# A change to a kernel

A Trainium2 kernel in raw Bass. Each change is traced through the code before it is run; then its result is given, and at the end why.

## The inputs

The reference program's inputs, by name, type and shape:

~~~text
x: float32 [1250, 768]
src: int32 [20000]
dst: int32 [20000]
L0_gnn_W1: float32 [768, 768]
L0_gnn_a_src1: float32 [8, 96]
L0_gnn_a_dst1: float32 [8, 96]
L0_gnn_b1: float32 [768]
L0_gnn_W2: float32 [768, 768]
L0_gnn_a_src2: float32 [1, 768]
L0_gnn_a_dst2: float32 [1, 768]
L0_gnn_b2: float32 [768]
L0_ffn_Wg: float32 [768, 4]
L0_ffn_bg: float32 [4]
L0_ffn_We: float32 [4, 768, 8]
L0_ffn_be: float32 [4, 8]
L0_ffn_W1: float32 [4, 8, 768, 384]
L0_ffn_b1: float32 [4, 8, 384]
L0_ffn_W2: float32 [4, 8, 384, 768]
L0_ffn_b2: float32 [4, 8, 768]
~~~

## The kernel

This version passes the check below. Parts that the changes do not touch are left out, as marked.

~~~python
import concourse.bass as bass
from concourse import mybir
from contextlib import ExitStack
F32 = mybir.dt.float32
F32R = mybir.dt.float32r
BF16 = mybir.dt.bfloat16
I32 = mybir.dt.int32
I16 = mybir.dt.int16
U16 = mybir.dt.uint16
ALU = mybir.AluOpType
ACT = mybir.ActivationFunctionType
AX = mybir.AxisListType
P = 128
N = 1250
NT = -(-N // P)
NP = NT * P
TAIL = N - (NT - 1) * P
D = 768
# ... lines 19 to 25 stand in the diff
EG = 8
E = G * EG
RC = G + E
TW = D + E
ROWS = NP + P
KG = 2
KE = 4
PAIRS = N * KG * KE
GATE_MIN = 1e-6
MIN_TILES = 1
# ... lines 36 to 43 left out
PARTS = ((0, 512), (512, 512), (1024, 256))
# ... lines 45 to 49 left out
def node_features(nc, s, x, w1, edge_src, edge_dst, att1):
    with ExitStack() as ctx:
        def sb(name, shape, dt=F32):
            return ctx.enter_context(nc.sbuf_tensor(name, shape, dt))
# ... lines 54 to 68 left out
        edge_i = sb("edge_i", [P, 2, ET], I32)
        dst_hi = sb("dst_hi", [P, ET])
        tile_ids_i = sb("tile_ids_i", [P, 2], I32)
        tile_ids = sb("tile_ids", [P, 2])
        tile_rev = sb("tile_rev", [P, 2])
        block_i = sb("block_i", [P, NT], I32)
        block_lo = s.block_col
        block_hi = sb("block_hi", [P, NT])
        tmax = sb("tmax", [P, 2])
        tmin = sb("tmin", [P, 2])
        hit = sb("hit", [P, 2, NT])
        ge = sb("ge", [P, 2, NT])
        span = sb("span", [P, 2, 2 * NT])
# ... lines 82 to 87 stand in the diff
        x_in, w_in, e_in, a_in = sem("x_in"), sem("w_in"), sem("e_in"), sem("a_in")
        consts, dve_step, act_step = sem("consts"), sem("dve_step"), sem("act_step")
        edge_step, ranged = sem("edge_step"), sem("ranged")
        pe_edges, pe_w1t, w1t_kept = sem("pe_edges"), sem("pe_w1t"), sem("w1t_kept")
        diag_low = sem("diag_low")
        diag, pe_wa, wa_kept = sem("diag"), sem("pe_wa"), sem("wa_kept")
        sqrt_done, normed, pe_xt, xt_kept = sem("sqrt_done"), sem("normed"), sem("pe_xt"), sem("xt_kept")
        pe_al, al_kept, pe_alc, stored = sem("pe_al"), sem("al_kept"), sem("pe_alc"), sem("stored")
        split_hi = sem("split_hi")
        id_done, stat_done = sem("id_done"), sem("stat_done")
        with nc.Block() as block:
# ... lines 99 to 107 left out
            def _(pool):
# ... lines 109 to 112 left out
                nc.gpsimd.iota(s.column[:, :], [[1, NP]], base=0, channel_multiplier=0).then_inc(consts, 1)
# ... lines 114 to 118 left out
                for a in range(2):
                    nc.gpsimd.affine_select(out=att_low[:, a], compare_op=ALU.is_ge, fill=0.0,
                                            in_=att_col[:, a].unsqueeze(2).broadcast_to([P, KD, H1]),
# ... lines 122 to 129 left out
            def _(dve):
                step = [0]
                def then(ins):
                    step[0] += 1
                    ins.then_inc(dve_step, 1)
                    dve.wait_ge(dve_step, step[0])
# ... lines 136 to 138 left out
                nc.vector.tensor_copy(s.src_f[:, :], edge_i[:, 0])
                then(nc.vector.tensor_copy(s.dst_f[:, :], edge_i[:, 1]))
                nc.vector.tensor_scalar(dst_hi[:, :], s.dst_f[:, :], 0.0, 4.0 * NP, ALU.is_lt, ALU.mult)
# ... lines 142 to 146 left out
                nc.vector.tensor_scalar(tile_rev[:, :], tile_ids[:, :], -1.0, float(ET), ALU.mult, ALU.add)
                nc.vector.tensor_scalar(tile_ids[:, :], tile_ids[:, :], 1.0, None, ALU.add)
                nc.vector.tensor_tensor(dst_hi[:, :], dst_hi[:, :], s.dst_f[:, :],
                                        ALU.add).then_inc(edge_step, 1)
                dve.wait_ge(pe_edges, 1)
                rest = ET - P
# ... lines 153 to 165 left out
                    last = nc.vector.tensor_scalar(span[:, c, NT:2 * NT], hit[:, c], tile_rev[:, c:c + 1],
                                                   None, ALU.mult)
                last.then_inc(edge_step, 1)
                dve.wait_ge(pe_edges, 2)
                nc.vector.tensor_reduce(span_col[:, :], ps_m[0:2 * NT, 0:2 * P], AX.X,
                                        ALU.max).then_inc(edge_step, 1)
                dve.wait_ge(pe_edges, 3)
                then(nc.vector.tensor_scalar(span_row[:, :], ps_m[0:1, 0:2 * NT], 1.0, None, ALU.max))
                then(nc.vector.tensor_scalar(span_fix[:, 0:NT], ps_m[0:1, NT:2 * NT], -1.0, float(ET),
                                             ALU.mult, ALU.add))
# ... lines 176 to 183 stand in the diff
                                          ps_x[:, j % 2, :, 0:HALF]).then_inc(w1t_kept, 1)
                dve.wait_ge(x_in, 16)
                with dve.Fori(0, NT) as t:
                    for half in range(2):
                        nc.vector.bn_stats(stats[:, bass.ds(t, 1), half, :],
                                           xs[:, bass.ds(t, 1), half * HALF:(half + 1) * HALF]).then_inc(stat_done, 1)
                dve.wait_ge(stat_done, 2 * NT)
                for t in range(NT):
                    last = nc.vector.bn_aggr(mv[:, t, :], stats[:, t, :, :].rearrange("p a b -> p (a b)"))
# ... lines 193 to 200 left out
                with dve.Fori(0, NT // 2) as i:
# ... lines 202 to 214 left out
            def _(act):
                act.dma_start(w1_raw[:, :, :], w1.rearrange("(k p) c -> p k c", p=P)).then_inc(w_in, 16)
                act.sem_inc(xt_kept, 2)
                act.wait_ge(w_in, 16)
                for k in range(KD):
                    nc.scalar.activation(s.w1_hi[:, k, :], w1_raw[:, k, :], ACT.Copy).then_inc(split_hi, 1)
                act.wait_ge(pe_wa, 1)
                nc.scalar.activation(wa[:, :, :], ps_m[:, 0:KD * 16].rearrange("p (k c) -> p k c", c=16),
                                     ACT.Copy).then_inc(wa_kept, 1)
                act.wait_ge(stat_done, 2 * NT + 1)
                nc.scalar.activation(rstd[:, 0], veps[:, :], ACT.Sqrt).then_inc(sqrt_done, 1)
                with act.Fori(0, NT // 2) as i:
                    for u in range(2):
                        t = 2 * i + u
                        act.wait_ge(pe_xt, t + 1)
                        nc.scalar.activation(
                            s.x_t[:, bass.ds(t, 1), :, :].rearrange("p o (b k) n -> p (o b) (k n)", b=2),
                            ps_x[:, u, :, 0:HALF], ACT.Copy).then_inc(xt_kept, 1)
                for c, (at, width) in enumerate(PARTS):
                    act.wait_ge(pe_al, c + 1)
                    nc.scalar.activation(al_rows[:, at:at + width], ps_al[0:16, c, 0:width],
                                         ACT.Copy).then_inc(al_kept, 1)
            @block.tensor
            def _(pe):
                pe.wait_ge(consts, 4)
                pe.wait_ge(edge_step, 1)
                for c, src in enumerate((s.dst_f, dst_hi)):
                    nc.tensor.transpose(ps_m[:, 2 * c * P:(2 * c + 1) * P], src[:, 0:P], s.ident[:, :])
                    last = nc.tensor.transpose(ps_m[0:ET - P, (2 * c + 1) * P:(2 * c + 2) * P], src[:, P:ET],
# ... lines 244 to 268 left out
                with pe.Fori(0, NT // 2) as i:
# ... lines 270 to 279 left out
                for c, (at, width) in enumerate(PARTS):
                    for k in range(KD):
                        last = nc.tensor.matmul(ps_al[0:16, c, 0:width], wa[:, k, :],
                                                s.x_t[:, at // P:(at + width) // P, k, :],
                                                start=(k == 0), stop=(k == KD - 1))
                    last.then_inc(pe_al, 1)
                pe.wait_ge(al_kept, 3)
                for t in range(NT):
                    last = nc.tensor.transpose(ps_m[:, t * 16:(t + 1) * 16], al_rows[:, t * P:(t + 1) * P],
                                               s.ident[0:16, 0:16])
                last.then_inc(pe_alc, 1)
def transform_and_count(nc, s):
    with ExitStack() as ctx:
        def sb(name, shape, dt=F32):
# ... lines 294 to 308 stand in the diff
        ps_h = ctx.enter_context(nc.psum_tensor("ps_h", [P, 2, 512], F32))
        ps_c = ctx.enter_context(nc.psum_tensor("ps_c", [P, 3, 512], F32))
        ps_t = ctx.enter_context(nc.psum_tensor("ps_t", [P, 3, 512], F32))
        al_in, zeroed, ones_set = sem("al_in"), sem("zeroed"), sem("ones_set")
        xhi_made, xlo_made, h_summed, h_kept = sem("xhi_made"), sem("xlo_made"), sem("h_summed"), sem("h_kept")
        onehot_made, onehot_used, rel_made = sem("onehot_made"), sem("onehot_used"), sem("rel_made")
        counted, counts_kept, turned, turned_kept = sem("counted"), sem("counts_kept"), sem("turned"), sem("turned_kept")
        mask_made, maxed, best_kept = sem("mask_made"), sem("maxed"), sem("best_kept")
        mask_out = [sem("mask_out0"), sem("mask_out1")]
        with nc.Block() as block:
            @block.sync
            def _(sp):
                sp.dma_start(al_src[:, :, :].rearrange("p h n -> p (h n)"),
                             s.al_dram.ap()[0:H1, :].rearrange("(o h) n -> o (h n)", o=1)
                             .broadcast_to([P, H1 * NP])).then_inc(al_in, 16)
# ... lines 324 to 330 stand in the diff
                    sp.wait_ge(mask_out[u], 16 * (NT // 2))
            @block.gpsimd
            def _(pool):
                nc.gpsimd.memset(s.h_ext[:, :, :, C1:C1 + 1], 1.0).then_inc(ones_set, 1)
                with pool.Fori(0, NT // 2) as i:
                    for u in range(2):
                        t = 2 * i + u
                        pool.wait_ge(xhi_made, t + 1)
                        nc.gpsimd.tensor_tensor(
                            xt_lo[:, u, :], s.x_t[:, bass.ds(t, 1), :, :].rearrange("p o k n -> p (o k n)"),
                            xt_hi[:, u, :].bitcast(F32), ALU.subtract).then_inc(xlo_made, 1)
            @block.scalar
# ... lines 343 to 348 stand in the diff
                        act.wait_ge(h_kept, t + 2)
# ... lines 350 to 355 stand in the diff
                                s.h_ext[:, bass.ds(t, 1), 4 * half:4 * half + 4, 0:C1]
                                .rearrange("p o h c -> p (o h) c"),
# ... lines 358 to 405 stand in the diff
                            now = dve.snap(freed)
                            dve.wait_ge(al_in, 16)
                            dve.wait_ge(maxed, now)
                        nc.vector.tensor_tensor_reduce(
                            junk[:, h % 2, :], mask[:, u, :], al_src[:, h, :], 1.0,
                            2.0 * NOT_A_NEIGHBOUR, ALU.add, ALU.max, best[:, u, h:h + 1]).then_inc(maxed, 1)
                    dve.reg_add(freed, freed, 2)
                    dve.wait_ge(maxed, (t + 1) * H1)
# ... lines 414 to 424 stand in the diff
                pe.wait_ge(zeroed, 1)
                made = pe.alloc_register("made_pe")
                pe.reg_mov(made, 0)
# ... lines 428 to 435 stand in the diff
                                             start=True, stop=False)
# ... lines 437 to 446 stand in the diff
                            last = nc.tensor.matmul(ps_c[:, c, 0:width], zeros[:, 0:P], zeros[:, 0:width],
                                                    start=False, stop=True)
                        last.then_inc(counted, 1)
                        pe.wait_ge(xlo_made, t + 1)
                        pe.wait_ge(h_kept, t + 2)
                        for half in range(2):
                            at = half * HALF
                            for k in range(KD):
                                hi, lo = (w[:, u, k * P:(k + 1) * P] for w in (xt_hi, xt_lo))
                                for n, (a, b) in enumerate(((hi, s.w1_hi), (hi, s.w1_lo), (lo, s.w1_hi))):
                                    last = nc.tensor.matmul(ps_h[:, half, 0:HALF], a, b[:, k, at:at + HALF],
                                                            start=(k == 0 and n == 0),
                                                            stop=(k == KD - 1 and n == 2))
                        last.then_inc(h_summed, 1)
                        pe.wait_ge(counts_kept, t + 2)
                        pe.wait_ge(turned_kept, t + 1)
                        for b in range(NT):
                            last = nc.tensor.transpose(ps_t[:, b // 4, (b % 4) * P:(b % 4 + 1) * P],
                                                       counts[:, b * P:(b + 1) * P], s.ident[:, :])
                        last.then_inc(turned, 1)
def attend_by_head(nc, s, bias1):
    with ExitStack() as ctx:
        def sb(name, shape, dt=F32):
            return ctx.enter_context(nc.sbuf_tensor(name, shape, dt))
        def sem(name):
            return ctx.enter_context(nc.semaphore(name))
# ... lines 473 to 490 left out
        step, rel_made, rel_turned, rel_kept, rel_out = (sem("c_step"), sem("rel_made_2"), sem("rel_turned"),
                                                         sem("rel_kept"), sem("rel_out"))
# ... lines 493 to 502 left out
        with nc.Block() as block:
            @block.sync
            def _(sp):
# ... lines 506 to 510 left out
                def load_rows(h, u):
                    sp.dma_start(steep[:, u, :], s.rel_dram.ap()[bass.ds(h, 1), :].broadcast_to([P, NP])) \
                      .then_inc(rows_in[u], 16)
                    sp.dma_start(flat[:, u, :], s.rel_dram.ap()[bass.ds(h + H1, 1), :].broadcast_to([P, NP])) \
                      .then_inc(rows_in[u], 16)
                def reciprocal_sums(h, u):
# ... lines 517 to 525 left out
                    sp.dma_start(scale_t[:, u, 0:N], s.zi_dram.ap()[bass.ds(h, 1), :].broadcast_to([C1, N])) \
# ... lines 527 to 530 left out
                with sp.Fori(0, H1 // 2 - 1) as i:
# ... lines 532 to 541 left out
            def _(pool):
# ... lines 543 to 547 left out
                def then(ins):
                    ins.then_inc(pool_step, 1)
                    pool.reg_add(steps, steps, 1)
                    done = pool.snap(steps)
                    pool.wait_ge(bias_in, 16)
                    pool.wait_ge(pool_step, done)
# ... lines 554 to 569 left out
                pool.sem_inc(elued, 1)
# ... lines 571 to 573 left out
                with pool.Fori(0, H1 // 2 - 1) as i:
# ... lines 575 to 580 left out
            def _(act):
                act.wait_ge(rel_turned, 1)
                for c, (at, width) in enumerate(PARTS):
                    act.wait_ge(rel_turned, c + 1)
                    nc.scalar.activation(rel_rows[:, at:at + width], ps_r[0:16, 0:width],
                                         ACT.Copy).then_inc(rel_kept, 1)
                act.wait_ge(step, 1)
                def keep_out(h, u):
# ... lines 589 to 591 left out
                    nc.scalar.activation(out_t[:, u, 0:1024].rearrange("p (a n) -> p a n", a=2),
                                         ps_o[u][0:C1 + 1, 0:2, :], ACT.Copy)
                    nc.scalar.activation(out_t[:, u, 1024:N], ps_o[u][0:C1 + 1, 2, 0:WID[2]],
                                         ACT.Copy).then_inc(out_kept, 1)
# ... lines 596 to 598 left out
                def exps(h, i, u, first):
                    act.wait_ge(rows_in[u], 32 * i + 32)
                    for t in range(NT):
# ... lines 602 to 606 left out
                        if t == 2 and not first:
                            keep_out(h - 1, 1 - u)
                def head(h, i, u, first=False, second=False):
                    exps(h, i, u, first)
                    if not first and not second:
                        exp_negative(h - 2)
                head(0, 0, 0, first=True)
                head(1, 0, 1, second=True)
                with act.Fori(1, H1 // 2) as i:
# ... lines 616 to 621 left out
            def _(dve):
                n = [0]
                def then(ins):
                    n[0] += 1
                    ins.then_inc(rel_made, 1)
                    dve.wait_ge(rel_made, n[0])
# ... lines 628 to 636 left out
                dve.sem_inc(joined, 2)
# ... lines 638 to 643 left out
                def head(h, u, first=False):
                    for t in range(NT):
# ... lines 646 to 653 left out
                        if t == 6 and not first:
                            invert_sums(h - 1, 1 - u)
                head(0, 0, first=True)
                head(1, 1)
                with dve.Fori(1, H1 // 2) as i:
# ... lines 659 to 675 left out
            def _(pe):
                pe.sem_inc(mixed, 2)
                pe.wait_ge(step, 1)
                for c, (at, width) in enumerate(PARTS):
                    if c:
                        pe.wait_ge(rel_kept, c)
                    for t in range(at // P, (at + width) // P):
                        last = nc.tensor.transpose(ps_r[0:16, t * P - at:(t + 1) * P - at],
# ... lines 684 to 698 left out
                with pe.Fori(1, H1 // 2) as i:
                    for u in range(2):
                        head(2 * i + u, u)
def transform_again(nc, s, w2, att2):
    with ExitStack() as ctx:
        def sb(name, shape, dt=F32):
            return ctx.enter_context(nc.sbuf_tensor(name, shape, dt))
        def sem(name):
            return ctx.enter_context(nc.semaphore(name))
# ... lines 708 to 722 left out
        with nc.Block() as block:
            @block.sync
            def _(sp):
# ... lines 726 to 729 left out
                sp.dma_start(att[:, :, :].rearrange("p a d -> p (a d)"), att2.broadcast_to([P, 2 * D])) \
                  .then_inc(a_in, 16)
            @block.gpsimd
            def _(pool):
# ... lines 734 to 737 left out
                with pool.Fori(0, NT // 2) as i:
# ... lines 739 to 745 left out
            def _(act):
                def split_g(t, u):
                    nc.scalar.activation(g_hi[:, u], s.g_t[:, :, bass.ds(t * P, P)], ACT.Copy).then_inc(ghi_made, 1)
                split_g(0, 0)
                for k in range(H1):
                    act.wait_ge(w_in[k % RAW], 16 * (k // RAW + 1))
                    nc.scalar.activation(w2_hi[:, k, :], w2_raw[:, k % RAW, :], ACT.Copy).then_inc(w_hi, 1)
                act.sem_inc(h_hi, 2)
                split_g(1, 1)
                with act.Fori(0, NT // 2) as i:
                    for u in range(2):
                        t = 2 * i + u
                        act.wait_ge(summed, t + 1)
                        nc.scalar.activation(
                            s.h2_hi[:, bass.ds(t, 1), 0:D].rearrange("p o (b d) -> p (o b) d", b=2),
                            ps[u][:, :, 0:HALF], ACT.Copy).then_inc(h_hi, 1)
                        nc.scalar.activation(g_hi[:, u], s.g_t[:, :, bass.ds((t + 2) % NT * P, P)],
                                             ACT.Copy).then_inc(ghi_made, 1)
            @block.vector
            def _(dve):
# ... lines 766 to 770 left out
                dve.sem_inc(al_made, 2)
                with dve.Fori(0, NT // 2) as i:
# ... lines 773 to 789 left out
            def _(pe):
                with pe.Fori(0, NT // 2) as i:
                    for u in range(2):
# ... lines 793 to 795 left out
                        for half in range(2):
                            at = half * HALF
                            for k in range(H1):
# ... lines 799 to 801 left out
                                for n, (a, b) in enumerate(((hi, w2_hi), (hi, w2_lo), (lo, w2_hi))):
                                    last = nc.tensor.matmul(ps[u][:, half, 0:HALF], a, b[:, k, at:at + HALF],
# ... lines 804 to 806 left out
def attention_again(nc, s):
    with ExitStack() as ctx:
        def sb(name, shape, dt=F32):
            return ctx.enter_context(nc.sbuf_tensor(name, shape, dt))
        def sem(name):
            return ctx.enter_context(nc.semaphore(name))
# ... lines 813 to 833 left out
        with nc.Block() as block:
            @block.sync
            def _(sp):
# ... lines 837 to 840 left out
                sp.dma_start(al_src[:, :], s.al2_dram.ap()[0:1, :].broadcast_to([P, NP])).then_inc(al_in, 16)
# ... lines 842 to 847 left out
                for a in range(2):
                    sp.dma_start(rows[:, a, :], s.rel2_dram.ap()[a:a + 1, :].broadcast_to([P, NP])).then_inc(rows_in, 16)
            @block.tensor
            def _(pe):
                for src, waits, turned, kept in ((s.al2_col, None, al_turned, al_kept), (rel, 5, rel_turned, rel_kept)):
                    if waits:
                        pe.wait_ge(step, waits)
                    for c, (at, width) in enumerate(PARTS):
                        for t in range(at // P, (at + width) // P):
                            last = nc.tensor.transpose(ps[0:2, c, t * P - at:(t + 1) * P - at], src[:, t, :],
# ... lines 858 to 861 left out
            def _(act):
                for rows_to, turned, kept in ((al_rows, al_turned, al_kept), (rel_rows, rel_turned, rel_kept)):
                    for c, (at, width) in enumerate(PARTS):
                        act.wait_ge(turned, c + 1)
                        nc.scalar.activation(rows_to[:, at:at + width], ps[0:2, c, 0:width],
                                             ACT.Copy).then_inc(kept, 1)
# ... lines 868 to 878 left out
                def then(ins):
                    n[0] += 1
                    ins.then_inc(step, 1)
                    dve.wait_ge(step, n[0])
# ... lines 883 to 907 left out
def mix_and_route(nc, s, x, bias2, wg, we, bg, be):
    with ExitStack() as ctx:
        def sb(name, shape, dt=F32):
            return ctx.enter_context(nc.sbuf_tensor(name, shape, dt))
        def sem(name):
            return ctx.enter_context(nc.semaphore(name))
# ... lines 914 to 942 left out
        with nc.Block() as block:
            @block.sync
            def _(sp):
                sp.dma_start(b_row[:, :], bias2.broadcast_to([P, D])).then_inc(br_in, 16)
                sp.dma_start(br[:, 0:G], bg.broadcast_to([P, G])).then_inc(br_in, 16)
                sp.dma_start(br[:, G:RC], be.broadcast_to([P, E])).then_inc(br_in, 16)
# ... lines 949 to 959 left out
                with sp.Fori(0, NT // 2 - 1) as i:
# ... lines 961 to 971 left out
            def _(pool):
# ... lines 973 to 975 left out
                with pool.Fori(0, NT // 2) as i:
# ... lines 977 to 985 left out
            def _(act):
                def split(t, u):
                    nc.scalar.activation(p_hi[:, u], s.prob2[:, :, bass.ds(t * P, P)], ACT.Copy).then_inc(phi_made, 1)
                split(0, 0)
                split(1, 1)
                with act.Fori(0, NT // 2) as i:
                    for u in range(2):
                        t = 2 * i + u
                        act.wait_ge(mixed, t + 1)
                        nc.scalar.activation(p_hi[:, u], s.prob2[:, :, bass.ds((t + 2) % NT * P, P)],
                                             ACT.Copy).then_inc(phi_made, 1)
                        act.wait_ge(turned, t + 1)
                        nc.scalar.activation(xf_t[:, u].rearrange("p (b k) n -> p b (k n)", b=2),
                                             ps_x[:, :, 0:HALF], ACT.Copy).then_inc(xft_kept, 1)
            @block.vector
            def _(dve):
# ... lines 1002 to 1011 left out
                def then(ins):
                    ins.then_inc(stat, 1)
                    dve.reg_add(steps, steps, 1)
                    done = dve.snap(steps)
                    dve.wait_ge(br_in, 48)
                    dve.wait_ge(stat, done)
                def normalize(t, i, u, first=False):
# ... lines 1019 to 1023 left out
                    if not first:
# ... lines 1025 to 1037 left out
                    if not first:
# ... lines 1039 to 1049 left out
                for t in range(2):
                    normalize(t, 0, t, first=True)
                with dve.Fori(1, NT // 2) as i:
# ... lines 1053 to 1055 left out
            def _(pe):
                pe.wait_ge(wr_in, 16 * (1 + G))
                def mix(i, u, half, first=False):
                    if not first:
                        pe.wait_ge(x2_made, 2 * i)
                    at = half * W2H
                    for k in range(NT):
                        hi, lo = p_hi[:, u, k, :], p_lo[:, u, k, :]
                        for n, (a, b) in enumerate(((hi, s.h2_hi), (hi, s.h2_lo), (lo, s.h2_hi))):
                            last = nc.tensor.matmul(ps_o[u][:, half, 0:W2H], a, b[:, k, at:at + W2H],
# ... lines 1066 to 1069 left out
                def turn(t, u, first=False):
                    pe.wait_ge(xf_made, t + 1)
                    if not first:
# ... lines 1073 to 1077 left out
                def route(t, u, first=False):
                    pe.wait_ge(xft_kept, t + 1)
                    if not first:
# ... lines 1081 to 1085 left out
                def step(t, i, u, first=False, second=False):
                    pe.wait_ge(plo_made, t + 1)
                    mix(i, u, 0, first or second)
                    if not first:
                        turn(t - 1, 1 - u, second)
                    mix(i, u, 1, first or second)
                    if not first:
                        route(t - 1, 1 - u, second)
                step(0, 0, 0, first=True)
                step(1, 0, 1, second=True)
                with pe.Fori(1, NT // 2) as i:
# ... lines 1097 to 1100 left out
def plan_experts(nc, s):
    with ExitStack() as ctx:
        def sb(name, shape, dt=F32):
            return ctx.enter_context(nc.sbuf_tensor(name, shape, dt))
        def sem(name):
            return ctx.enter_context(nc.semaphore(name))
# ... lines 1107 to 1109 left out
        before = sb("before", [P, EG, EG])
# ... lines 1111 to 1135 left out
        place_i = sb("place_i", [P, 3, NT, E], I32)
# ... lines 1137 to 1144 left out
        lane_i = sb("lane_i", [P, 1], I32)
# ... lines 1146 to 1149 left out
        level_i = sb("level_i", [1, NT], I32)
# ... lines 1151 to 1155 left out
        ps_t = ctx.enter_context(nc.psum_tensor("ps_gates_t", [P, 3, 512], F32))
# ... lines 1157 to 1162 left out
        with nc.Block() as block:
# ... lines 1164 to 1188 left out
            def _(act):
# ... lines 1190 to 1192 left out
                for c, (at, width) in enumerate(PARTS):
                    act.wait_ge(turned, c + 1)
                    nc.scalar.activation(s.gates_t[:, at:at + width], ps_t[0:E, c, 0:width],
                                         ACT.Copy).then_inc(kept, 1)
                act.wait_ge(started, 1)
                with act.Fori(0, E // 2) as i:
                    for u in range(2):
                        e = 2 * i + u
                        start = act.value_load(s.starts[0:1, bass.ds(e, 1)], min_val=LEAD, max_val=LIST - NT)
                        act.wait_ge(listed, e + 3)
                        nc.scalar.activation(list_part[:, :, bass.ds(start, NT)],
                                             ps_l[u][:, 0:2 * NT].rearrange("p (b a) -> p b a", b=2),
                                             ACT.Copy).then_inc(list_read, 1)
                        act.wait_ge(list_read, e + 1)
            @block.vector
            def _(dve):
                n = [0]
                def then(ins):
                    n[0] += 1
                    ins.then_inc(step, 1)
                    dve.wait_ge(step, n[0])
# ... lines 1214 to 1217 left out
                nc.vector.tensor_copy(lane_b[:, :], s.column[:, 0:P])
# ... lines 1219 to 1222 left out
                nc.vector.tensor_tensor(weight[:, :, :], el, peak[:, :].unsqueeze(2).broadcast_to([P, NT * G, EG]),
                                        ALU.subtract)
                nc.vector.tensor_tensor(g_weight[:, :, :], gl, g_peak[:, :].unsqueeze(2).broadcast_to([P, NT, G]),
                                        ALU.subtract).then_inc(shifted, 1)
                wide = [P, NT * G, EG, EG]
                nc.vector.tensor_tensor(ahead[:, :, :, :], el.unsqueeze(2).broadcast_to(wide),
                                        el.unsqueeze(3).broadcast_to(wide), ALU.is_gt)
                nc.vector.tensor_tensor(tied[:, :, :, :], el.unsqueeze(2).broadcast_to(wide),
                                        el.unsqueeze(3).broadcast_to(wide), ALU.is_equal)
                g_wide = [P, NT, G, G]
                nc.vector.tensor_tensor(g_ahead[:, :, :, :], gl.unsqueeze(2).broadcast_to(g_wide),
                                        gl.unsqueeze(3).broadcast_to(g_wide), ALU.is_gt)
                then(nc.vector.tensor_tensor(g_tied[:, :, :, :], gl.unsqueeze(2).broadcast_to(g_wide),
                                             gl.unsqueeze(3).broadcast_to(g_wide), ALU.is_equal))
                nc.vector.tensor_tensor(tied[:, :, :, :], tied[:, :, :, :],
                                        before_b[:, :, :].unsqueeze(1).broadcast_to(wide), ALU.mult)
                then(nc.vector.tensor_tensor(g_tied[:, :, :, :], g_tied[:, :, :, :],
                                             before_b[:, 0:G, 0:G].unsqueeze(1).broadcast_to(g_wide), ALU.mult))
# ... lines 1241 to 1246 left out
                all_g = g_sel[:, :, :].rearrange("p t g -> p (t g)").unsqueeze(2).broadcast_to([P, NT * G, EG])
# ... lines 1248 to 1266 left out
                nc.vector.tensor_tensor(weight[:, :, :], weight[:, :, :],
                                        total[:, :].unsqueeze(2).broadcast_to([P, NT * G, EG]), ALU.mult)
                then(nc.vector.tensor_tensor(g_weight[:, :, :], g_weight[:, :, :],
                                             g_total[:, :].unsqueeze(2).broadcast_to([P, NT, G]), ALU.mult))
# ... lines 1271 to 1274 left out
                all_g = g_weight[:, :, :].rearrange("p t g -> p (t g)").unsqueeze(2).broadcast_to([P, NT * G, EG])
# ... lines 1276 to 1280 left out
                nc.vector.tensor_scalar(place_i[:, 1], place_i[:, 0], 7, None, ALU.arith_shift_right)
# ... lines 1282 to 1287 left out
                then(nc.vector.tensor_tensor(
                    in_tile[:, :, :, :].rearrange("p t e a -> p (t e) a"),
                    tile_at[:, :, :].rearrange("p t e -> p (t e)").unsqueeze(2).broadcast_to([P, NT * E, NT]),
                    tile_bf[:, :].unsqueeze(1).broadcast_to([P, NT * E, NT]), ALU.is_equal))
# ... lines 1292 to 1296 left out
                nc.vector.tensor_tensor(over[:, :, :], ps_n[0:1, 0:E].unsqueeze(2).broadcast_to([1, E, NT]),
                                        level[:, :].unsqueeze(1).broadcast_to([1, E, NT]), ALU.is_gt)
# ... lines 1299 to 1311 left out
                def match(e, u):
                    wide = [P, NT, P]
                    nc.vector.tensor_tensor(one_row[:, u], lane_b[:, :].unsqueeze(1).broadcast_to(wide),
                                            row_b[:, :, bass.ds(e, 1)].broadcast_to(wide),
                                            ALU.is_equal).then_inc(rows_made, 1)
                with dve.Fori(0, E // 2) as i:
# ... lines 1318 to 1326 left out
                then(nc.vector.tensor_scalar(padding[:, :], list_f[:, :], 0.0, None, ALU.is_equal))
# ... lines 1328 to 1331 left out
            def _(pe):
# ... lines 1333 to 1340 left out
                for c, (at, width) in enumerate(PARTS):
                    for t in range(at // P, (at + width) // P):
                        last = nc.tensor.transpose(ps_t[0:E, c, t * P - at:(t + 1) * P - at], gates[:, t, :],
# ... lines 1344 to 1346 left out
                pe.sem_inc(listed, 2)
                def list_expert(e, u, first=False):
                    pe.wait_ge(rows_made, e + 1)
                    if not first:
# ... lines 1351 to 1357 left out
                for u in range(2):
                    list_expert(u, u, first=True)
                with pe.Fori(1, E // 2) as i:
                    for u in range(2):
                        list_expert(2 * i + u, u)
def run_experts(nc, s, w1, b1, w2):
    with ExitStack() as ctx:
        def sb(name, shape, dt=F32):
            return ctx.enter_context(nc.sbuf_tensor(name, shape, dt))
        def sem(name):
            return ctx.enter_context(nc.semaphore(name))
        ROW = KD * HID
        PIECE = ROW // 3
# ... lines 1371 to 1376 left out
        index = sb("index", [P, 1], I32)
        to_index = sb("to_index", [P, 1], I32)
# ... lines 1379 to 1387 left out
        ps_t = ctx.enter_context(nc.psum_tensor("ps_ht", [P, 512], F32))
# ... lines 1389 to 1396 left out
        def tiles_of(eng, e):
            return eng.value_load(s.tiles[0:1, bass.ds(e, 1)], min_val=MIN_TILES, max_val=NT)
        def over_tiles(eng, name, tile):
# ... lines 1400 to 1405 left out
            def expert(e, start=False, last=False):
                one(e, True, start, last)
                tiles = tiles_of(eng, e)
                with eng.If(tiles > 1):
                    with eng.Fori(1, tiles):
                        one(e, False)
            expert(0, start=True)
            with eng.Fori(1, E - 1) as e:
# ... lines 1414 to 1416 left out
        with nc.Block() as block:
            @block.sync
            def _(sp):
                def load(e, u):
# ... lines 1421 to 1425 left out
                    sp.dma_start(b1_all[:, bass.ds(e % RING, 1), :].rearrange("p o m -> p (o m)"),
                                 b1[bass.ds(e, 1), :].broadcast_to([P, HID])).then_inc(b1_in, 16)
# ... lines 1428 to 1434 left out
                with sp.Fori(1, E // 2) as i:
# ... lines 1436 to 1443 left out
            def _(pool):
# ... lines 1445 to 1473 left out
                pool.sem_inc(ready, 1)
# ... lines 1475 to 1483 left out
            def _(act):
                def split(raw, hi, piece, u, made):
                    at = piece * PIECE
                    nc.scalar.activation(hi[:, u, at:at + PIECE], raw[:, u, at:at + PIECE],
                                         ACT.Copy).then_inc(made, 1)
                def split_x(k):
                    act.wait_ge(turned, k + 1)
                    nc.scalar.activation(xt_hi[:, :, :].rearrange("p (b k) n -> p b (k n)", b=2),
                                         ps_x[:, :, 0:HALF], ACT.Copy).then_inc(x_hi_made, 1)
                def weights(e, which):
                    raw, hi, arrived, made = ((raw1, w1_hi, w1_in, w1_hi_made), (raw2, w2_hi, w2_in, w2_hi_made))[which]
                    act.wait_ge(arrived, 16 * e + 16)
                    for piece in range(3):
                        at = piece * PIECE
                        u = bass.ds(e % 2, 1)
                        nc.scalar.activation(hi[:, u, at:at + PIECE], raw[:, u, at:at + PIECE],
                                             ACT.Copy).then_inc(made, 1)
                def tile(k, e, head, start, last):
# ... lines 1502 to 1509 left out
                    nc.scalar.activation(ht_hi[:, :, :].rearrange("p k n -> p (k n)"), ps_t[:, 0:HID],
                                         ACT.Copy).then_inc(h_hi_made, 1)
# ... lines 1512 to 1518 left out
            def _(dve):
# ... lines 1520 to 1525 left out
                def weights(e, which):
                    raw, hi, lo, halved, made = ((raw1, w1_hi, w1_lo, w1_hi_made, w1_lo_made),
                                                 (raw2, w2_hi, w2_lo, w2_hi_made, w2_lo_made))[which]
                    for piece in range(3):
                        at = piece * PIECE
                        u = bass.ds(e % 2, 1)
                        dve.wait_ge(halved, 3 * e + piece + 1)
                        nc.vector.tensor_tensor(lo[:, u, at:at + PIECE], raw[:, u, at:at + PIECE],
                                                hi[:, u, at:at + PIECE].bitcast(F32),
# ... lines 1535 to 1542 left out
                def tile(k, e, head, start, last):
# ... lines 1544 to 1557 left out
                    nc.vector.tensor_tensor(ht_lo[:, :, :].rearrange("p k n -> p (k n)"), ps_t[:, 0:HID],
# ... lines 1559 to 1564 left out
                dve.sem_inc(y_made, 1)
# ... lines 1566 to 1571 left out
            def _(pe):
# ... lines 1573 to 1578 left out
                def down(k, u):
                    pe.wait_ge(h_lo_made, k)
                    pe.wait_ge(y_made, k + 1)
                    for half in range(2):
                        for c in range(KH):
                            at = c * D + half * HALF
                            hi, lo = ht_hi[:, c, :], ht_lo[:, c, :]
                            for n, (a, b) in enumerate(((hi, w2_hi), (hi, w2_lo), (lo, w2_hi))):
                                last = nc.tensor.matmul(ps_y[:, half, 0:HALF], a,
                                                        b[:, bass.ds(u, 1), at:at + HALF]
# ... lines 1589 to 1592 left out
                def tile(k, e, head, start, last):
# ... lines 1594 to 1598 left out
                    for c in range(KD):
                        hi, lo = xt_hi[:, c, :], xt_lo[:, c, :]
                        for n, (a, b) in enumerate(((hi, w1_hi), (hi, w1_lo), (lo, w1_hi))):
# ... lines 1602 to 1616 left out
                    for c in range(KH):
                        last_t = nc.tensor.transpose(ps_t[:, c * P:(c + 1) * P], h_act[:, c * P:(c + 1) * P],
# ... lines 1619 to 1623 left out
def finish(nc, s, b2, out):
    with ExitStack() as ctx:
        def sb(name, shape, dt=F32):
            return ctx.enter_context(nc.sbuf_tensor(name, shape, dt))
        def sem(name):
            return ctx.enter_context(nc.semaphore(name))
# ... lines 1630 to 1665 left out
def program(nc, x, edge_src, edge_dst, w1, att1, bias1, w2, att2, bias2, wg, we, bg, be, ew1, eb1, ew2, eb2, out):
    s = Shared()
    s.early = []
    with ExitStack() as ctx:
        def sb(name, shape, dt=F32, where=ctx, side="left"):
            return where.enter_context(nc.sbuf_tensor(name, shape, dt, side=side))
# ... lines 1672 to 1682 left out
        s.column = sb("column", [P, NP], I16)
# ... lines 1684 to 1688 left out
        with ExitStack() as layer1:
            with ExitStack() as inputs1:
                s.ranges = sb("ranges", [1, 2 * NT], I32, where=inputs1)
                s.block_col = sb("block_col", [P, NT], where=inputs1)
                s.src_f = sb("src_f", [P, ET], where=inputs1)
                s.dst_f = sb("dst_f", [P, ET], where=inputs1)
# ... lines 1695 to 1714 left out
        with ExitStack() as routing:
            s.tiles = sb("tiles", [1, E], I32, where=routing)
            s.starts = sb("starts", [1, E], I32, where=routing)
            s.list_i = sb("list_i", [P, LIST], I32, where=routing)
# ... lines 1719 to 1722 left out
def kernel(**inputs):
# ... lines 1724 to 1726 left out
    def edges(ends):
        padded = np.full(ET * P, -1, np.int32)
        padded[:EDGES] = ends
        return padded.reshape(ET, P).T
# ... lines 1731 to 1735 left out
    x = np.zeros((NP, D), np.float32)
# ... lines 1737 to 1764 left out
~~~

## The check

Each version is built for the chip and then run in the instruction-level simulator with its race detector on. The run must end, and the outputs must be finite and agree with the reference within bounds. A version can fail by a data race, a semaphore race, a deadlock, NaN or inf, wrong values, a read of memory that it has not written, or a refusal by the build. The simulator fills memory that was never written with NaN and refuses most reads of bytes that still belong to an earlier tile.

## Change 1, to the kernel above

~~~diff
--- before.py
+++ after.py
@@ -19,7 +19,8 @@
 KD = D // P
 HALF = D // 2
 EDGES = 20000
-ET = -(-EDGES // P)
+EP = -(-EDGES // (2 * P))
+ET = 2 * EP
 H1 = 8
 C1 = D // H1
 G = 4
@@ -82,6 +83,7 @@
         span_col = sb("span_col", [2 * NT, 1])
         span_row = sb("span_row", [1, 2 * NT])
         span_fix = sb("span_fix", [1, 2 * NT])
+        span_i = sb("span_i", [1, 2 * NT], I32)
         ps_x = ctx.enter_context(nc.psum_tensor("ps_x", [P, 2, 2, 512], F32))
         ps_al = ctx.enter_context(nc.psum_tensor("ps_al", [P, 3, 512], F32))
         ps_m = ctx.enter_context(nc.psum_tensor("ps_m", [P, 512], F32))
@@ -176,8 +178,9 @@
                 then(nc.vector.tensor_scalar(span_fix[:, NT:2 * NT], span_row[:, 0:NT], -1.0, None, ALU.add))
                 then(nc.vector.tensor_tensor(span_fix[:, 0:NT], span_fix[:, 0:NT], span_fix[:, NT:2 * NT],
                                              ALU.min))
-                nc.vector.tensor_copy(s.ranges[:, 0:NT], span_fix[:, 0:NT])
-                nc.vector.tensor_copy(s.ranges[:, NT:2 * NT], span_row[:, 0:NT])
+                nc.vector.tensor_copy(span_i[:, 0:NT], span_fix[:, 0:NT])
+                then(nc.vector.tensor_scalar(span_i[:, NT:2 * NT], span_row[:, 0:NT], 1.0, None, ALU.add))
+                nc.vector.tensor_scalar(s.ranges[:, :], span_i[:, :], 1, None, ALU.arith_shift_right)
                 for j in range(KD):
                     dve.wait_ge(pe_w1t, j + 1)
                     nc.vector.tensor_copy(w1_t[:, j, :].rearrange("p (b d) -> p b d", b=2),
@@ -294,15 +297,15 @@
             return ctx.enter_context(nc.sbuf_tensor(name, shape, dt))
         def sem(name):
             return ctx.enter_context(nc.semaphore(name))
-        HOTS = 4
+        HOTS = 2
         al_src = sb("al_src", [P, H1, NP])
         xt_hi = sb("xt_hi", [P, 2, D], F32R)
         xt_lo = sb("xt_lo", [P, 2, D], F32R)
         counts = sb("counts", [P, NP])
         mask = sb("mask", [P, 2, NP], BF16)
         junk = sb("junk", [P, 2, NP], BF16)
-        one_src = sb("one_src", [P, HOTS, NP], BF16)
-        one_dst = sb("one_dst", [P, HOTS, P], BF16)
+        one_src = sb("one_src", [P, HOTS, 2, NP], BF16)
+        one_dst = sb("one_dst", [P, HOTS, 2, P], BF16)
         dst_rel = sb("dst_rel", [P, ET])
         zeros = sb("zeros", [P, 512], BF16)
         best = sb("best", [P, 2, H1])
@@ -324,7 +327,7 @@
                 with sp.Fori(0, NT // 2) as i:
                     for u in range(2):
                         t = 2 * i + u
-                        sp.wait_ge(mask_made, t + 1)
+                        sp.wait_ge(mask_made, t + 2)
                         sp.dma_start(s.mask_dram.ap()[bass.ds(t, 1), :, :].rearrange("o p n -> (o p) n"),
                                      mask[:, u, :]).then_inc(mask_out[u], 16)
                 for u in range(2):
@@ -343,6 +346,7 @@
             def _(act):
                 act.sem_inc(h_kept, 2)
                 act.sem_inc(turned_kept, 1)
+                act.sem_inc(counts_kept, 1)
                 with act.Fori(0, NT // 2) as i:
                     for u in range(2):
                         t = 2 * i + u
@@ -350,6 +354,12 @@
                         nc.scalar.activation(
                             xt_hi[:, u, :], s.x_t[:, bass.ds(t, 1), :, :].rearrange("p o k n -> p (o k n)"),
                             ACT.Copy).then_inc(xhi_made, 1)
+                        act.wait_ge(counted, t + 1)
+                        act.wait_ge(mask_made, t + 1)
+                        act.wait_ge(turned_kept, t + 1)
+                        nc.scalar.activation(counts[:, 0:1024], ps_c[:, 0:2, :].rearrange("p a n -> p (a n)"),
+                                             ACT.Copy)
+                        nc.scalar.activation(counts[:, 1024:NP], ps_c[:, 2, 0:256], ACT.Copy).then_inc(counts_kept, 1)
                         act.wait_ge(h_summed, t + 1)
                         for half in range(2):
                             last = nc.scalar.activation(
@@ -358,48 +368,46 @@
                                 ps_h[:, half, 0:HALF].rearrange("p (h c) -> p h c", c=C1), ACT.Copy)
                         last.then_inc(h_kept, 1)
                         act.wait_ge(turned, t + 1)
-                        last = nc.scalar.activation(
+                        nc.scalar.activation(
                             s.count[:, 0:8, bass.ds(t * P, P)],
                             ps_t[:, 0:2, :].rearrange("p a (b n) -> p (a b) n", n=P), ACT.Copy)
-                        last = nc.scalar.activation(
+                        nc.scalar.activation(
                             s.count[:, 8:NT, bass.ds(t * P, P)],
-                            ps_t[:, 2, 0:2 * P].rearrange("p (b n) -> p b n", n=P), ACT.Copy)
-                        last.then_inc(turned_kept, 1)
+                            ps_t[:, 2, 0:2 * P].rearrange("p (b n) -> p b n", n=P),
+                            ACT.Copy).then_inc(turned_kept, 1)
             @block.vector
             def _(dve):
                 nc.vector.memset(zeros[:, :], 0.0).then_inc(zeroed, 1)
-                dve.sem_inc(counts_kept, 1)
+                dve.sem_inc(mask_made, 1)
                 made = dve.alloc_register("made_dve")
                 dve.reg_mov(made, 0)
                 freed = dve.alloc_register("freed")
                 dve.reg_mov(freed, 0)
-                def block_of(t, i, u, first_pair=False):
-                    nc.vector.tensor_scalar(dst_rel[:, :], s.dst_f[:, :],
-                                            s.block_col[:, bass.ds(t, 1)],
+                def one_hots(t):
+                    nc.vector.tensor_scalar(dst_rel[:, :], s.dst_f[:, :], s.block_col[:, bass.ds(t, 1)],
                                             None, ALU.subtract).then_inc(rel_made, 1)
                     dve.wait_ge(rel_made, t + 1)
-                    first = dve.value_load(s.ranges[0:1, bass.ds(t, 1)], min_val=0, max_val=ET - 1)
-                    end = dve.value_load(s.ranges[0:1, bass.ds(t + NT, 1)], min_val=1, max_val=ET)
+                    first = dve.value_load(s.ranges[0:1, bass.ds(t, 1)], min_val=0, max_val=EP - 1)
+                    end = dve.value_load(s.ranges[0:1, bass.ds(t + NT, 1)], min_val=1, max_val=EP)
                     with dve.Fori(first, end) as e:
                         m = dve.snap(made)
                         dve.wait_ge(onehot_used, m + 1)
-                        nc.vector.tensor_scalar(one_src[:, m % HOTS, :], s.column[:, :],
-                                                s.src_f[:, bass.ds(e, 1)], None, ALU.is_equal)
-                        nc.vector.tensor_scalar(one_dst[:, m % HOTS, :], s.column[:, 0:P],
-                                                dst_rel[:, bass.ds(e, 1)], None,
-                                                ALU.is_equal).then_inc(onehot_made, 1)
+                        for q in range(2):
+                            nc.vector.tensor_scalar(one_src[:, m % HOTS, q, :], s.column[:, :],
+                                                    s.src_f[:, bass.ds(2 * e + q, 1)], None, ALU.is_equal)
+                            last = nc.vector.tensor_scalar(one_dst[:, m % HOTS, q, :], s.column[:, 0:P],
+                                                           dst_rel[:, bass.ds(2 * e + q, 1)], None,
+                                                           ALU.is_equal)
+                        last.then_inc(onehot_made, 1)
                         dve.reg_add(made, made, 1)
-                    dve.wait_ge(counted, t + 1)
-                    dve.wait_ge(turned_kept, t + 1)
-                    nc.vector.tensor_copy(counts[:, 0:1024], ps_c[:, 0:2, :].rearrange("p a n -> p (a n)"))
-                    nc.vector.tensor_copy(counts[:, 1024:NP], ps_c[:, 2, 0:256]).then_inc(counts_kept, 1)
+                def largest(t, i, u, first=False):
                     dve.wait_ge(counts_kept, t + 2)
-                    if not first_pair:
+                    if not first:
                         dve.wait_ge(mask_out[u], 16 * i)
                     nc.vector.tensor_scalar(mask[:, u, :], counts[:, :], 0.0, NOT_A_NEIGHBOUR,
                                             ALU.is_equal, ALU.mult).then_inc(mask_made, 1)
                     dve.wait_ge(al_in, 16)
-                    dve.wait_ge(mask_made, t + 1)
+                    dve.wait_ge(mask_made, t + 2)
                     for h in range(H1):
                         if h >= 2:
                             dve.reg_add(freed, freed, 1)
@@ -414,11 +422,19 @@
                     nc.vector.tensor_copy(s.al_max[:, bass.ds(t, 1), :].rearrange("p o h -> p (o h)"),
                                           best[:, u, :]).then_inc(best_kept, 1)
                     dve.wait_ge(best_kept, t + 1)
-                for t in range(2):
-                    block_of(t, 0, t, first_pair=True)
-                with dve.Fori(1, NT // 2) as i:
-                    for u in range(2):
-                        block_of(2 * i + u, i, u)
+                one_hots(0)
+                one_hots(1)
+                largest(0, 0, 0, first=True)
+                one_hots(2)
+                largest(1, 0, 1, first=True)
+                with dve.Fori(1, NT // 2 - 1) as i:
+                    one_hots(2 * i + 1)
+                    largest(2 * i, i, 0)
+                    one_hots(2 * i + 2)
+                    largest(2 * i + 1, i, 1)
+                one_hots(NT - 1)
+                largest(NT - 2, NT // 2 - 1, 0)
+                largest(NT - 1, NT // 2 - 1, 1)
             @block.tensor
             def _(pe):
                 pe.sem_inc(onehot_used, HOTS)
@@ -428,8 +444,8 @@
                 with pe.Fori(0, NT // 2) as i:
                     for u in range(2):
                         t = 2 * i + u
-                        first = pe.value_load(s.ranges[0:1, bass.ds(t, 1)], min_val=0, max_val=ET - 1)
-                        end = pe.value_load(s.ranges[0:1, bass.ds(t + NT, 1)], min_val=1, max_val=ET)
+                        first = pe.value_load(s.ranges[0:1, bass.ds(t, 1)], min_val=0, max_val=EP - 1)
+                        end = pe.value_load(s.ranges[0:1, bass.ds(t + NT, 1)], min_val=1, max_val=EP)
                         pe.wait_ge(counts_kept, t + 1)
                         for c, (at, width) in enumerate(PARTS):
                             nc.tensor.matmul(ps_c[:, c, 0:width], zeros[:, 0:P], zeros[:, 0:width],
@@ -437,10 +453,11 @@
                         with pe.Fori(first, end) as e:
                             m = pe.snap(made)
                             pe.wait_ge(onehot_made, m + 1)
-                            for c, (at, width) in enumerate(PARTS):
-                                last = nc.tensor.matmul(ps_c[:, c, 0:width], one_dst[:, m % HOTS, :],
-                                                        one_src[:, m % HOTS, at:at + width],
-                                                        start=False, stop=False)
+                            for q in range(2):
+                                for c, (at, width) in enumerate(PARTS):
+                                    last = nc.tensor.matmul(ps_c[:, c, 0:width], one_dst[:, m % HOTS, q, :],
+                                                            one_src[:, m % HOTS, q, at:at + width],
+                                                            start=False, stop=False)
                             last.then_inc(onehot_used, 1)
                             pe.reg_add(made, made, 1)
                         for c, (at, width) in enumerate(PARTS):
~~~

### Trace

1. The hunks in order, with NT = 10, NP = 1280.
 - Constants: EP = ceil(20000/256) = 79 and ET = 158 (it was 157).
 - New `span_i` [1,20] I32.
 - `s.ranges` is built through `span_i` and a right shift by 1, with one more `then` on `dve_step`.
 - HOTS 4 → 2; `one_src` and `one_dst` gain a dimension of 2.
 - The sync wait on `mask_made` becomes t+2.
 - The scalar engine primes `counts_kept` and now copies `ps_c` (3 banks) to `counts`, behind `counted`, `mask_made`, `turned_kept`.
 - Two `last =` bindings go; the `turned_kept` increment stays on the second copy.
 - Vector: primes `mask_made`; `block_of` splits into `one_hots` and `largest`, and `one_hots` runs one block ahead.
 - PE: range bounds use EP, and each trip has six matmuls.

2. ET = 158. `padded = np.full(ET * P, -1, ...)` and `reshape(ET, P).T` make column 157 wholly -1. Could an all-padding column be hit by a block? Its dst_hi is -1 + 5120 = 5119 and its maximum is -1; no block starts at or below -1, and none reaches 5119. The hit lines are left out, but column 156 already has 96 padded entries. The PE transpose of `src[:, P:ET]` writes 30 partitions, `ps_m[0:ET-P]`, from the same ET. In the one-hot, src = -1 never equals a column in 0..1279, and dst_rel = -1-128t never equals 0..127. The column contributes zero.

3. Range arithmetic. `span_row` is the exclusive end, at least 1 and at most 158; `span_fix[0:NT]` is min(first, end-1). The new values are first>>1 and (end+1)>>1. For first = 157 and end = 158 they are 78 and 79, inside `max_val=EP - 1` and `max_val=EP`. For first = 15, end = 32: 7 and 16, so columns 14..31 are covered. For an empty block: first 0, end 1 → 0 and 1, one trip whose one_dst is zero. An odd end of 31 gives 16, so column 31 is read, and it exists. Extra columns 14 or 31 belong to other blocks and match no dst row here. No edge is counted twice, since pairs are disjoint.

4. Operands and order in `span_i`. The copy into `span_i[:, 0:NT]` has no increment; the following `then(...)` waits for the instruction after it. The printed `tied`/`g_tied` pair does the same: an unmarked `tensor_tensor` on `tied`, then a marked one, then a read of `tied` in the next stage. The Trainium skill's PSUM page describes the vector queue as strict FIFO, and the wait sits after the later instruction, so both halves are complete. `span_fix` and `span_row` were each waited by `then`. The shift is int32 to int32 with immediate 1, the form of the printed `place_i ... 7, None, ALU.arith_shift_right`. The values reach 159, exact in fp32 before conversion. All 20 elements of `s.ranges` are written, and readers are in the next function's block.

5. Does the extra `then` shift another wait on `dve_step`? The DVE helper counts in `step[0]`, so its own waits follow. The printed waits of the other engines name `edge_step`, `stat_done`, `consts` and others. Whether a left-out line waits on `dve_step` cannot be seen; no printed line does.

6. Space. `one_src` is 2·2·1280·2 = 10,240 bytes against 4·1280·2 = 10,240; `one_dst` stays at 1,024. The other growth is 80 bytes plus 4 bytes per ET array (8 for `edge_i`). Small.

7. One-hot ring. PE primes `onehot_used` with 2. At m = 0 and 1 the waits for 1 and 2 pass. At m = 2 the wait for 3 needs one completed pair, pair 0, whose slot 0 is reused. At m = 57 it needs 58 = 2+56, so pairs 0..55, and slot 1 was last used by pair 55. `last.then_inc(onehot_used, 1)` sits on the sixth matmul, and matmuls complete in program order by the TensorE page of the Trainium skill. `onehot_made` is on the fourth vector instruction of the pair. The largest column index is 2·78+1 = 157 < 158.

8. `dst_rel` reuse. Formerly `counted` lay between the last reader and the next write. Now `one_hots(0)` is followed at once by `one_hots(1)`, whose first instruction overwrites `dst_rel` while the last `one_dst` comparison may have just been issued. Is this write after read unordered? Both are on the vector engine. Its page in the Trainium skill says the next op does not start until the pipe empties; the warning there concerns read after write. The printed pair `tile_rev <- tile_ids` followed directly by `tile_ids <- tile_ids` is the same form in code the race detector accepts. The new read after write is gated by `dve.wait_ge(rel_made, t + 1)`. With t increasing 0,1,2,... one increment each, the count matches.

9. Order of the vector calls. one_hots 0, 1; largest 0; one_hots 2; largest 1. For i = 1: oh3, L2, oh4, L3. For i = 3: oh7, L6, oh8, L7. Then oh9, L8, L9. Each runs once and ascending, so `mask_made`, `best_kept`, `maxed` and `freed` (+8 per block) keep their sequence. The store wait is 16·i: L2 has i = 1, one store on slot 0; L8 has i = 4, four stores. Correct.

10. Deadlock, first trips. PE t=0 waits `counts_kept` ≥ 1, primed by scalar. After one_hots(0), `counted` = 1. Scalar t=0 has `counted` 1, `mask_made` 1 (primed), `turned_kept` 1 (primed), copies and raises `counts_kept` to 2. PE does its `ps_h` matmuls after `xlo_made`, raises `h_summed`, transposes, and reaches t=1 with `counts_kept` 2. None of this needs largest(0), so vector can finish one_hots(1) with only two slots. `counted` = 2; scalar t=1 needs `mask_made` 2, which largest(0) gives after one_hots(1), with `counts_kept` 2 already there. Does one_hots(2) then block? It needs PE at t=2, thus `counts_kept` 3, thus `mask_made` 2 and `turned_kept` 2; both precede it.

11. Middle and last. one_hots(5) needs copy 4, which needs `mask_made` 5 = prime + masks 0..3; L3 precedes one_hots(5). At the end L8 waits `counts_kept` 10, i.e. copy 8; its mask raises `mask_made` to 10; scalar t=9 waits for 10, copies, `counts_kept` 11; L9 waits for 11. No cycle.

12. `counts` has one buffer. Copy t+1 overwrites it after `mask_made` ≥ t+2 (mask t read it) and `turned_kept` ≥ t+2 (raised after `turned`, so the transposes of t read it). The readers of tile t wait for `counts_kept` t+2. The first, unmarked activation precedes the marked one in a FIFO queue, the form of `keep_out`. Both sides are ordered.

13. PSUM. `ps_c` is read by scalar after `counted`; PE's next zeroing matmuls wait for `counts_kept`. `ps_h` and `ps_t` keep their gates, and vector no longer touches PSUM here, so no bank is shared in time. A flattened two-bank ScalarE read is contiguous fp32, 1024 elements; the last part is `ps_c[:, 2, 0:256]` into 1024:1280.

14. Semaphores. `mask_made` now has a prime and all increments from vector; sync's t+2, scalar's t+1 and vector's t+2 fit it. `counts_kept` is raised only by scalar: the prime moved from vector together with the copy. Each wait can be met by one order of increments only. `mask[:, u]` is reused only after `mask_out[u]`, and `maxed` covers the reductions.

15. Weighing. Pair ranges, ring, lookahead and moved copy all close. The riskiest new access is the scalar write of the single `counts` buffer while vector runs a block ahead, closed by `act.wait_ge(mask_made, t + 1)` with `turned_kept`; next is the unguarded `dst_rel` rewrite, closed by the same-engine order of step 8. What remains is the left-out lines on `dve_step` and the builder's register budget with six inlined copies instead of four. The forecast is that the version passes.

Verdict before the run: it passes the check (chance of passing: 87 in 100).

### Result

The version failed with a data race.

~~~text
RaceCondition: Single-core race (core 0)
WRITE(dst_rel) without proper synchronization with prior op READ(dst_rel) which is DVE instruction #121, but this WRITE is only synchronized with DVE instructions through #119.
Prior Instruction I-718 : DVE TensorScalarPtr out=[dt.bfloat16@one_dst_set:R[DVE_tmp_716][[512, 128], [1, 128]]] in=[dt.int16@column_set:[[1280, 128], [1, 128]], dt.float32@dst_rel_set:R[DVE_tmp_719][[158, 128], [1, 1]]] op0=AluOpType.is_equal reverse0=False op1=AluOpType.bypass reverse1=False apply_transpose=False is_tensor_scalar_addr=False is_scalar_tensor_tensor=False is_tensor_tensor_scan=False negate_second_output=False 
Current Instruction I-746 : DVE TensorScalarPtr out=[dt.float32@dst_rel_set:[[158, 128], [1, 158]]] in=[dt.float32@dst_f_set:[[158, 128], [1, 158]], dt.float32@block_col_set+1:[[10, 128], [1, 1]]] op0=AluOpType.subtract reverse0=False op1=AluOpType.bypass reverse1=False apply_transpose=False is_tensor_scalar_addr=False is_scalar_tensor_tensor=False is_tensor_tensor_scan=False negate_second_output=False  update:S[rel_made]++1
~~~

## Trying a fix

The current instruction, I-746, reads `block_col_set+1`: it is the `dst_rel` rewrite of `one_hots(1)`. The prior one, I-718, is a `one_dst` comparison in the loop of `one_hots(0)`, vector instruction #121; the rewrite is ordered only through #119. The old `block_of` waited for `counted` between the two, and PE raised that after consuming every pair. Splitting it took that wait off the vector engine and put `one_hots(0)` directly before `one_hots(1)`. The ring wait `onehot_used >= m + 1` with HOTS = 2 covers only pairs up to m - 2, and `rel_made` counts the rewrite itself. Step 8 trusted queue order. The repair can await the final pair's readers: `onehot_made` counts each pair on its last comparison, so waiting for `made` after the loop covers all `one_hots` calls.

~~~diff
--- before.py
+++ after.py
@@ -401,4 +401,5 @@
                         last.then_inc(onehot_made, 1)
                         dve.reg_add(made, made, 1)
+                    dve.wait_ge(onehot_made, dve.snap(made))
                 def largest(t, i, u, first=False):
                     dve.wait_ge(counts_kept, t + 2)
~~~

After the loop `made` equals the pairs issued, and `onehot_made` reaches it only when the last comparison finishes, so the next `dst_rel` write is ordered after every reader. The vector engine alone raises that semaphore, so this wait needs no other engine and adds no cycle. The snap follows the register's updates, as with `freed`. No memory is added; one further register value per inlined call is needed. A second fault hidden by the early stop is the main risk. Chance of passing: 86 in 100.

The patched version passed the check.

The pass confirms that waiting for the last comparison's `onehot_made` closes the race; the patched version was not run on a chip. It removes the reported race and keeps the lookahead. The vector engine now waits for its own comparisons after each `one_hots` call. Only `one_hots(0)` and `one_hots(1)` are adjacent, so one such wait between those two calls would be another place to mend it; that was not run.

## Why change 1 failed

The deciding rule comes from the message: the check does not take the vector queue's order alone as ordering this write after the earlier read. A wait that covers the read's completion, or an explicit drain, must lie between them. Before the change, `dve.wait_ge(counted, t + 1)` supplied it through PE.

The run does not show whether a chip would go wrong: the stale values measured on the vector page are reads after a write, and this is a write after a read.

The trace in hindsight. Step 8 went wrong. It found the exact pair and the lost wait, then closed on "the next op does not start until the pipe empties". The same page adds that a next op that is not held starts earlier, and the checker grants no such blanket order.

The other support was `tile_rev` followed by the in-place `tile_ids` update, which passes. That shows one adjacent write after read is accepted there, not that all are: there the second instruction reads and updates `tile_ids` in place, while here the rewrite of `dst_rel` reads `dst_f` and `block_col`. Whether that is what separates the two was not run.

Step 15 ranked the rewrite second and called it closed by the order of step 8. What would have shown the risk is the list of calls in step 9: 0 and 1 stand side by side, while every later `one_hots` follows a `largest`, whose waits on later vector instructions also cover the earlier comparisons. The ring count of step 7 holds, but it protects `one_src` and `one_dst`, not `dst_rel`. The patched version leaves the order of step 9 as it is.

To carry over. When a wait on another engine's result moves off an engine so that it can run ahead, list each scratch buffer that the wait also protected on the old engine, and find a completion wait before its next overwrite. On the vector engine, do not let queue order or the pipe's emptying between ops stand in for that wait when, as here, the overwrite is not an in-place update.
